# A change to a kernel

A Trainium2 kernel in Tile. Each change is traced through the code before it is run; then its result is given, and at the end why.

## The inputs

From the reference program:

~~~python
kernel_name = 'mk_sandwich_d1_jaxref_r4_4ece8e'
~~~

The reference program's inputs, by name, type and shape:

~~~text
L0_attn_x: float32 [16, 512, 256]
L0_attn_in_proj_w: float32 [1288, 256]
L0_attn_conv_w: float32 [768, 4]
L0_attn_conv_b: float32 [768]
L0_attn_dt_bias: float32 [8]
L0_attn_A_log: float32 [8]
L0_attn_D: float32 [8]
L0_attn_norm_w: float32 [512]
L0_attn_out_proj_w: float32 [256, 512]
L0_ffn_W1: float32 [1024, 256]
L0_ffn_b1: float32 [1024]
L0_ffn_W2: float32 [256, 1024]
L0_ffn_b2: float32 [256]
~~~

## The kernel

This version passes the check below.

~~~python
from contextlib import ExitStack
import concourse.bass as bass
import concourse.tile as tile
from concourse import mybir
from concourse.masks import make_identity
from concourse._compat import with_exitstack
F32 = mybir.dt.float32
BF16 = mybir.dt.bfloat16
AF = mybir.ActivationFunctionType
ALU = mybir.AluOpType
AX = mybir.AxisListType
PSUM = bass.MemoryType.PSUM
P = 128
L = 512
NC = L // P
DM = 256
DI = 512
NST = 128
NH = 8
HD = 64
CONV = DI + 2 * NST
NCV = CONV // P
DPROJ = 2 * DI + 2 * NST + NH
NJ = DI // P
FF = 1024
NF = FF // P
EPS = 1e-5
ATANH = [
    0.12144778747160243, 0.10715370454912052, 0.14308298362334984, 0.1999944417776,
    0.333333377501784,
]
@with_exitstack
def mamba_ffn_kernel(
    ctx: ExitStack,
    tc: tile.TileContext,
    x: bass.AP,
    w_in: bass.AP,
    conv_w: bass.AP,
    conv_b: bass.AP,
    dt_bias: bass.AP,
    a_log: bass.AP,
    d_skip: bass.AP,
    norm_w: bass.AP,
    w_out: bass.AP,
    w1: bass.AP,
    b1: bass.AP,
    w2: bass.AP,
    b2: bass.AP,
    out: bass.AP,
):
    nc = tc.nc
    NB = x.shape[0]
    const = ctx.enter_context(tc.tile_pool(name="const", bufs=1))
    io = ctx.enter_context(tc.tile_pool(name="io", bufs=3))
    sa = ctx.enter_context(tc.tile_pool(name="sa", bufs=2))
    three = ctx.enter_context(tc.tile_pool(name="three", bufs=3))
    one = ctx.enter_context(tc.tile_pool(name="one", bufs=1))
    big = ctx.enter_context(tc.tile_pool(name="big", bufs=5))
    sb = ctx.enter_context(tc.tile_pool(name="sb", bufs=2))
    small = ctx.enter_context(tc.tile_pool(name="small", bufs=3))
    dram = ctx.enter_context(tc.tile_pool(name="dram", bufs=2, space=bass.MemoryType.DRAM))
    ps_a = ctx.enter_context(tc.tile_pool(name="ps_a", bufs=4, space=PSUM))
    ps_tr = ctx.enter_context(tc.tile_pool(name="ps_tr", bufs=2, space=PSUM))
    ps_c = ctx.enter_context(tc.tile_pool(name="ps_c", bufs=2, space=PSUM))
    xin = {}
    def load_x(b):
        xt = io.tile([P, NC, DM], F32, tag="xin", name=f"xin_{b}")
        nc.sync.dma_start(xt, x[b].rearrange("(c p) d -> p c d", p=P))
        xin[b] = xt
    load_x(0)
    ident = const.tile([P, P], F32)
    make_identity(nc, ident)
    ones = const.tile([P, P], F32)
    nc.gpsimd.memset(ones, 1.0)
    incl = const.tile([P, P], F32)
    nc.gpsimd.affine_select(
        out=incl, in_=ones, compare_op=ALU.is_ge, fill=0.0, base=0,
        pattern=[[1, P]], channel_multiplier=-1,
    )
    after = const.tile([P, P], F32)
    nc.gpsimd.affine_select(
        out=after, in_=ones, compare_op=ALU.is_gt, fill=0.0, base=0,
        pattern=[[-1, P]], channel_multiplier=1,
    )
    mhalf = const.tile([P, NC], F32)
    nc.gpsimd.memset(mhalf, -0.5)
    win_sb = const.tile([P, 2, DI + CONV], F32)
    win_v = w_in.rearrange("(k p) n -> p k n", p=P)
    nc.sync.dma_start(win_sb[:, :, DI:], win_v[:, :, DI : DI + CONV])
    cw_sb = const.tile([P, NCV, 4], F32)
    nc.scalar.dma_start(cw_sb, conv_w)
    cb_sb = const.tile([P, NCV], F32)
    nc.scalar.dma_start(cb_sb, conv_b)
    wdt_sb = const.tile([P, 2, 32], F32)
    nc.gpsimd.memset(wdt_sb, 0.0)
    nc.sync.dma_start(wdt_sb[:, :, 0:NH], win_v[:, :, DI + CONV :])
    load_x(1)
    nc.sync.dma_start(win_sb[:, :, 0:DI], win_v[:, :, 0:DI])
    load_x(2)
    dtb = const.tile([P, NH], F32)
    nc.scalar.dma_start(dtb, dt_bias.partition_broadcast(P))
    alog = const.tile([P, NH], F32)
    nc.scalar.dma_start(alog, a_log.partition_broadcast(P))
    dsk = const.tile([P, NJ], F32)
    for q in range(2):
        nc.scalar.dma_start(
            dsk[q * HD : (q + 1) * HD, :],
            d_skip.rearrange("(j q) -> q j", q=2)[q].partition_broadcast(HD),
        )
    nw_sb = const.tile([P, DI // P], F32)
    nc.scalar.dma_start(nw_sb, norm_w)
    b1_sb = const.tile([P, NF], F32)
    nc.scalar.dma_start(b1_sb, b1)
    b2_sb = const.tile([P, DM], F32)
    nc.scalar.dma_start(b2_sb, b2.partition_broadcast(P))
    wo_sb = const.tile([P, DI // P, DM], F32)
    nc.sync.dma_start(wo_sb, w_out.rearrange("(k p) n -> p k n", p=P))
    w1_in = one.tile([P, NF, L], F32, tag="hT", name="w1_in")
    w1_sb = w1_in[:, 0 : 2 * FF // L, :].rearrange("p f t -> p (f t)").rearrange(
        "p (k n) -> p k n", k=2
    )
    nc.sync.dma_start(w1_sb, w1.rearrange("(k p) n -> p k n", p=P))
    w1_bf = const.tile([P, 2, FF], BF16)
    w2_sb = const.tile([P, NF, DM], F32)
    nc.sync.dma_start(w2_sb, w2.rearrange("(k p) n -> p k n", p=P))
    negA = const.tile([P, NH], F32)
    nc.scalar.activation(negA, alog, AF.Exp)
    nc.vector.tensor_scalar_mul(negA, negA, -1.0)
    x3p_0 = one.tile([P, 3, 2, L], BF16, tag="x3p", name="low_2")
    ternaries = {
        1: (w1_sb, w1_in[:, 4:8, :].rearrange("p f t -> p (f t)"), w1_bf),
        2: (w2_sb, x3p_0.rearrange("p j k t -> p (j k t)")[:, 0 : 4 * L], w2_sb),
    }
    halves = {}
    def scales(n):
        if n == 1:
            for k in range(DI // P):
                nc.scalar.activation(
                    wo_sb[:, k, :], wo_sb[:, k, :], AF.Copy, scale=nw_sb[:, k : k + 1]
                )
        w, low, _ = ternaries[n]
        part = small.tile([P, 1], F32, tag="tpart", name=f"tpart_{n}")
        flat = w.rearrange("p k n -> p (k n)")
        nc.scalar.activation(low, flat, AF.Abs, accum_out=part)
        yield 2.0
        tot = ps_tr.tile([P, 512], F32, tag="tr", name=f"ttot_{n}")
        nc.tensor.matmul(tot[:, 0:1], ones, part, start=True, stop=True)
        half = const.tile([P, 1], F32, name=f"thalf_{n}")
        nc.vector.tensor_scalar(half, tot[:, 0:1], 1.0 / (DM * FF), 1e-8, ALU.mult, ALU.max)
        nc.vector.tensor_scalar_mul(half, half, 0.5)
        nhalf = const.tile([P, 1], F32, name=f"tnhalf_{n}")
        nc.vector.tensor_scalar_mul(nhalf, half, -1.0)
        for j in range(4):
            at = slice(j * 512, (j + 1) * 512)
            nc.gpsimd.tensor_scalar(low[:, at], flat[:, at], nhalf, None, ALU.is_lt)
        halves[n] = half
        yield 1.0
    def ternary(n):
        w, low, dst = ternaries[n]
        flat, to = w.rearrange("p k n -> p (k n)"), dst.rearrange("p k n -> p (k n)")
        for j in range(4):
            at = slice(j * 512, (j + 1) * 512)
            nc.vector.scalar_tensor_tensor(
                to[:, at], flat[:, at], halves[n], low[:, at], ALU.is_gt, ALU.subtract
            )
            yield 1.0
    class Norm:
        def __init__(self, src, name):
            self.src = src
            self.st = small.tile([P, NC, 6], F32, tag="st", name=f"st_{name}")
            self.mv = small.tile([P, NC, 2], F32, tag="mv", name=f"mv_{name}")
            self.rs = small.tile([P, NC], F32, tag="rs", name=f"rs_{name}", bufs=4)
            self.off = small.tile([P, NC], F32, tag="off", name=f"off_{name}", bufs=6)
        def stats(self, *chunks):
            for c in chunks:
                nc.vector.bn_stats(self.st[:, c, :], self.src[:, c, :])
                nc.vector.bn_aggr(self.mv[:, c, :], self.st[:, c, :])
        def scale(self, lo, hi):
            rs = self.rs[:, lo:hi]
            nc.vector.tensor_scalar_add(rs, self.mv[:, lo:hi, 1], EPS)
            nc.gpsimd.tensor_tensor(rs, rs, mhalf[:, lo:hi], ALU.pow)
        def offset(self, lo, hi):
            nc.vector.tensor_scalar_mul(self.off[:, lo:hi], self.mv[:, lo:hi, 0], -1.0)
            self.scale(lo, hi)
            nc.gpsimd.tensor_tensor(
                self.off[:, lo:hi], self.off[:, lo:hi], self.rs[:, lo:hi], ALU.mult
            )
        def shift(self, lo, hi, more=None):
            self.scale(lo, hi)
            nc.gpsimd.tensor_tensor(
                self.off[:, lo:hi], self.mv[:, lo:hi, 0], self.rs[:, lo:hi], ALU.mult
            )
            if more is not None:
                nc.gpsimd.tensor_tensor(
                    self.off[:, lo:hi], self.off[:, lo:hi], more[:, lo:hi], ALU.add
                )
        def normal(self, dst, *chunks):
            for c in chunks:
                nc.scalar.activation(
                    dst[:, c, :], self.src[:, c, :], AF.Identity,
                    bias=self.off[:, c : c + 1], scale=self.rs[:, c : c + 1],
                )
        def apply(self, dst, *chunks):
            for c in chunks:
                nc.vector.tensor_scalar(
                    dst[:, c, :], self.src[:, c, :], self.rs[:, c : c + 1],
                    self.off[:, c : c + 1], ALU.mult, ALU.subtract,
                )
    def transposed(dst, src, name):
        for k in range(2):
            pt = ps_tr.tile([P, 512], F32, tag="tr", name=f"pt_{name}_{k}")
            for c in range(NC):
                nc.tensor.transpose(
                    pt[:, c * P : (c + 1) * P], src[:, c, k * P : (k + 1) * P], ident
                )
            nc.scalar.copy(dst[:, k, :], pt)
    def heads(t):
        return t.rearrange("p (h d) -> p h d", h=NH)
    def stage_a(b, kinds, lag=1):
        x1, x1T = normed.pop(b)
        xbc = sa.tile([P, NCV, L], F32, tag="xbc", name=f"xbc_{b}")
        zs = three.tile([P, NJ, L], F32, tag="zs", name=f"zs_{b}")
        dt = sa.tile([P, NC, NH], F32, tag="dt", name=f"dt_{b}")
        seqs[b] = dict(x1=x1, dt=dt, xbc=xbc, zs=zs)
        late = []
        def block(m):
            pm = ps_a.tile([P, L], F32, tag="a", name=f"pm_{b}_{m}")
            for k in range(2):
                nc.tensor.matmul(
                    pm, win_sb[:, k, DI + m * P : DI + (m + 1) * P], x1T[:, k, :],
                    start=(k == 0), stop=(k == 1),
                )
            cv = sb.tile([P, L], F32, tag="cv", name=f"cv_{b}_{m}", bufs=3)
            nc.scalar.activation(cv, pm, AF.Copy, scale=cw_sb[:, m, 3:4])
            for j in range(1, 4):
                nc.vector.scalar_tensor_tensor(
                    cv[:, j:], pm[:, 0 : L - j], cw_sb[:, m, 3 - j : 4 - j], cv[:, j:],
                    ALU.mult, ALU.add,
                )
            late.append(
                lambda: nc.scalar.activation(
                    xbc[:, m, :], cv, AF.Silu, bias=cb_sb[:, m : m + 1]
                )
            )
            if len(late) > lag:
                late.pop(0)()
        def z_block(j):
            pz = ps_a.tile([P, L], F32, tag="a", name=f"pz_{b}_{j}")
            for k in range(2):
                nc.tensor.matmul(
                    pz, win_sb[:, k, j * P : (j + 1) * P], x1T[:, k, :],
                    start=(k == 0), stop=(k == 1),
                )
            nc.scalar.activation(zs[:, j, :], pz, AF.Silu)
        def dt_rows():
            pq = ps_a.tile([P, L], F32, tag="a", name=f"pq_{b}")
            for k in range(2):
                for c in range(NC):
                    nc.tensor.matmul(
                        pq[32 * c : 32 * (c + 1), 0:P], wdt_sb[:, k, :],
                        x1T[:, k, c * P : (c + 1) * P], start=(k == 0), stop=(k == 1),
                    )
            rows = small.tile([P, P], F32, tag="dtr", name=f"dtr_{b}", bufs=1)
            nc.scalar.copy(rows, pq[:, 0:P])
            return rows
        def dt_turned(rows):
            pq = ps_a.tile([P, L], F32, tag="a", name=f"pqt_{b}")
            nc.tensor.transpose(pq[:, 0:P], rows, ident)
            nc.vector.tensor_tensor(
                dt, pq[:, 0:P].rearrange("p (c h) -> p c h", c=NC)[:, :, 0:NH],
                dtb.unsqueeze(1).to_broadcast([P, NC, NH]), ALU.add,
            )
            neg = small.tile([P, NC * NH], F32, tag="sp_n", name=f"sp_n_{b}", bufs=2)
            df = dt.rearrange("p c h -> p (c h)")
            nc.vector.scalar_tensor_tensor(neg, df, -1.0, df, ALU.mult, ALU.min)
            nc.vector.tensor_scalar_min(neg, neg, -1e-7)
            seqs[b]["neg"] = neg
        blocks, zs_left = list(range(NCV)), list(range(NJ))
        for kind in kinds:
            if kind == "b":
                block(blocks.pop(0))
                yield 1.72
            elif kind == "z":
                z_block(zs_left.pop(0))
                yield 1.72
            elif kind == "d":
                rows = dt_rows()
                yield 0.6
            else:
                dt_turned(rows)
                yield 0.3
        seqs[b].update(late=late, block=block)
    def stage_a5(b):
        seqs[b].pop("block")(NCV - 1)
        yield 1.72
    def stage_a6(b):
        for act in seqs[b].pop("late"):
            act()
        yield 0.1
    def stage_a1(b):
        late = seqs[b]["late"]
        while late:
            late.pop()()
        yield from stage_sil(b)
    def stage_sil(b):
        s = seqs[b]
        s["sil"] = small.tile([P, NC * NH], F32, tag="sp_s", name=f"sp_s_{b}", bufs=1)
        nc.scalar.activation(s["sil"], s["neg"], AF.Silu)
        yield 0.1
    def stage_a0(b):
        norm = Norm(xin[b], f"a{b}")
        norm.stats(0, 1)
        yield 0.2
        norm.stats(2, 3)
        norm.offset(0, NC)
        yield 0.4
        x1 = three.tile([P, NC, DM], F32, tag="x1", name=f"x1_{b}")
        norm.normal(x1, 0, 1, 2, 3)
        normed[b] = x1
        yield 0.4
    def stage_t0(b):
        x1 = normed[b]
        x1T = one.tile([P, 2, L], F32, tag="x1T", name=f"x1T_{b}")
        transposed(x1T, x1, f"a{b}")
        normed[b] = x1, x1T
        yield 0.9
    def stage_a2(b):
        W = NC * NH
        dt, neg, sil = seqs[b]["dt"], seqs[b].pop("neg"), seqs[b].pop("sil")
        df = dt.rearrange("p c h -> p (c h)")
        z = small.tile([P, W], F32, tag="sp_z", name=f"sp_z_{b}", bufs=1)
        nc.vector.scalar_tensor_tensor(z, neg, 2.0, sil, ALU.mult, ALU.subtract)
        nc.vector.reciprocal(z, z)
        nc.vector.tensor_mul(z, z, sil)
        e = small.tile([P, W], F32, tag="sp_e", name=f"sp_e_{b}", bufs=1)
        nc.vector.tensor_mul(e, z, z)
        yield 0.15
        acc = small.tile([P, W], F32, tag="sp_a", name=f"sp_a_{b}", bufs=1)
        nc.vector.tensor_scalar_mul(acc, e, ATANH[0])
        for k in ATANH[1:3]:
            nc.vector.scalar_tensor_tensor(acc, acc, k, e, ALU.add, ALU.mult)
        yield 0.15
        for k in ATANH[3:]:
            nc.vector.scalar_tensor_tensor(acc, acc, k, e, ALU.add, ALU.mult)
        yield 0.15
        nc.vector.scalar_tensor_tensor(acc, acc, 1.0, z, ALU.add, ALU.mult)
        nc.vector.tensor_scalar_max(df, df, 0.0)
        nc.vector.scalar_tensor_tensor(df, acc, 2.0, df, ALU.mult, ALU.add)
        a = small.tile([P, NC, NH], F32, tag="a", name=f"a_{b}")
        nc.vector.tensor_tensor(a, dt, negA.unsqueeze(1).to_broadcast([P, NC, NH]), ALU.mult)
        yield 0.25
        yield from sums_of(b, a)
    def sums_of(b, a):
        W = NC * NH
        af = a.rearrange("p c h -> p (c h)")
        pd = ps_tr.tile([P, 512], F32, tag="tr", name=f"pd_{b}")
        for i, tri in enumerate((after, ones)):
            nc.tensor.matmul(pd[:, i * W : (i + 1) * W], tri, af, start=True, stop=True)
        nc.tensor.matmul(pd[0:W, 2 * W : 2 * W + P], af, incl, start=True, stop=True)
        sums = small.tile([P, 2, W], F32, tag="sums", name=f"sums_{b}")
        pc = pd[0:W, 2 * W : 2 * W + P]
        cum = small.tile([W, P], F32, tag="cum", name=f"cum_{b}", bufs=1)
        nc.scalar.copy(cum, pc)
        nc.vector.tensor_copy(sums.rearrange("p i w -> p (i w)"), pd[:, 0 : 2 * W])
        raw = dram.tile([W, P], F32, tag="raw", name=f"raw_{b}")
        nc.sync.dma_start(raw, cum)
        seqs[b].update(sums=sums, cum=cum, raw=raw)
        yield 0.15
        turned = pd[:, 2 * W + P : 3 * W + P]
        nc.tensor.transpose(turned, cum, ident[0:W, 0:W])
        cums = small.tile([P, W], F32, tag="cums", name=f"cums_{b}", bufs=2)
        nc.vector.tensor_copy(cums, turned)
        seqs[b].update(cums=cums)
        yield 0.15
    def stage_b0(b):
        s = seqs[b]
        s["dec"] = small.tile([P, 2, NC, NH], F32, tag="dec", name=f"dec_{b}")
        nc.scalar.activation(
            s["dec"].rearrange("p i c h -> p (i c h)"), s["sums"].rearrange("p i w -> p (i w)"),
            AF.Exp,
        )
        ecum = small.tile([NC * NH, P], F32, tag="ecum", name=f"ecum_{b}", bufs=1)
        nc.scalar.activation(ecum, s.pop("cum"), AF.Exp)
        s["way"] = dram.tile([NC * NH, P], F32, tag="way", name=f"way_{b}")
        nc.sync.dma_start(s["way"], ecum)
        yield 0.1
    def stage_d(b):
        s = seqs[b]
        s["ct"] = one.tile([P, NC - 1, NH, P], F32, tag="ct", name=f"ct_{b}")
        nc.sync.dma_start(
            s["ct"].rearrange("p c h t -> p (c h t)"),
            s.pop("way")[NH:, :].rearrange("w t -> (w t)").partition_broadcast(P),
        )
        yield 0.1
    def stage_e(b):
        s = seqs[b]
        xbc, ct = s["xbc"], s["ct"]
        for c in range(1, NC):
            nc.gpsimd.tensor_tensor(
                ct[:, c - 1], ct[:, c - 1],
                xbc[:, 5, c * P : (c + 1) * P].unsqueeze(1).to_broadcast([P, NH, P]), ALU.mult,
            )
            yield 0.7 if c == 1 else 0.15
    def stage_r(b, *chunks):
        mts = seqs[b].setdefault("mts", [])
        for c in chunks:
            mt = big.tile([P, NH, P], F32, tag="mt", name=f"mt_{b}_{c}")
            nc.sync.dma_start(
                mt.rearrange("p h t -> p (h t)"),
                seqs[b]["raw"][c * NH : (c + 1) * NH, :].rearrange("h t -> (h t)")
                .partition_broadcast(P),
            )
            mts.append(mt)
            yield 0.1
    def stage_s_v(b, *chunks):
        s = seqs[b]
        for c in chunks:
            mt = s["mts"][c]
            for h in range(NH):
                nc.vector.tensor_scalar(
                    mt[:, h, :], mt[:, h, :], s["cums"][:, c * NH + h : c * NH + h + 1], 0.0,
                    ALU.subtract, ALU.min,
                )
                if h % 2 == 1:
                    yield 0.25
    def stage_s(b, *chunks):
        s = seqs[b]
        for c in chunks:
            mt = s["mts"][c]
            for h in range(NH):
                nc.scalar.activation(
                    mt[:, h, :], mt[:, h, :], AF.Relu,
                    bias=s["cums"][:, c * NH + h : c * NH + h + 1], scale=-1.0,
                )
                if h % 2 == 1:
                    yield 0.25
    def stage_b1(b, *chunks, sign=-1.0):
        for c in chunks:
            mt = seqs[b]["mts"][c]
            nc.scalar.activation(mt, mt, AF.Exp, scale=sign)
            yield 0.1
    def stage_b2(b):
        s = seqs[b]
        dt, xbc, zs, dec, mts = s["dt"], s["xbc"], s["zs"], s["dec"], s["mts"]
        ct = s["ct"]
        def over_d(t):
            return t.unsqueeze(2).to_broadcast([P, NH, HD])
        s["rms"] = small.tile([P, NC], F32, tag="rms", name=f"rms_{b}")
        sq = small.tile([P, NC, P], F32, tag="sq", name=f"sq_{b}", bufs=1)
        def squares(c, y):
            nc.scalar.activation(y, zs[:, :, c * P : (c + 1) * P], AF.Square)
            nc.gpsimd.tensor_tensor(y[:, 0:2, :], y[:, 0:2, :], y[:, 2:4, :], ALU.add)
            nc.gpsimd.tensor_tensor(sq[:, c, :], y[:, 0, :], y[:, 1, :], ALU.add)
        def root(lo, hi):
            pss = ps_tr.tile([P, 512], F32, tag="tr", name=f"pss_{b}_{lo}")
            for c in range(lo, hi):
                nc.tensor.matmul(
                    pss[:, c : c + 1], sq[:, c, :], ones[:, 0:1], start=True, stop=True
                )
            rms = s["rms"][:, lo:hi]
            nc.vector.tensor_scalar(rms, pss[:, lo:hi], 1.0 / DI, EPS, ALU.mult, ALU.add)
            nc.gpsimd.tensor_tensor(rms, rms, mhalf[:, lo:hi], ALU.pow)
        def prepare(c):
            n = f"{b}_{c}"
            tok = slice(c * P, (c + 1) * P)
            px = ps_a.tile([P, 512], F32, tag="a", name=f"px_{n}")
            for m in range(4):
                nc.tensor.transpose(px[:, m * P : (m + 1) * P], xbc[:, m, tok], ident)
            xdt = sb.tile([P, DI], F32, tag="xdt", name=f"xdt_{n}")
            nc.vector.tensor_tensor(heads(xdt), heads(px), over_d(dt[:, c, :]), ALU.mult)
            pg = ps_tr.tile([P, 512], F32, tag="tr", name=f"pg_{n}")
            nc.tensor.matmul(pg[:, 0:P], xbc[:, 4, tok], xbc[:, 5, tok], start=True, stop=True)
            nc.tensor.transpose(pg[:, P : 2 * P], xbc[:, 4, tok], ident)
            cbt = pg[:, 0:P]
            nc.vector.tensor_tensor(cbt, cbt, incl, ALU.mult)
            bT = xend = None
            if c < NC - 1:
                bT = sb.tile([P, P], F32, tag="bT", name=f"bT_{n}")
                nc.vector.tensor_copy(bT, pg[:, P : 2 * P])
                xend = sb.tile([P, DI], F32, tag="xend", name=f"xend_{n}")
                nc.gpsimd.tensor_tensor(
                    heads(xend), heads(xdt), over_d(dec[:, 0, c, :]), ALU.mult
                )
            nc.vector.tensor_tensor(
                mts[c], mts[c], cbt.unsqueeze(1).to_broadcast([P, NH, P]), ALU.mult
            )
            return xdt, bT, xend
        state = None
        ready = prepare(0)
        yield 0.8
        ready_1 = prepare(1)
        yield 0.8
        for c in range(NC):
            n = f"{b}_{c}"
            tok = slice(c * P, (c + 1) * P)
            xdt, bT, xend = ready
            if c < NC - 1:
                pst = ps_a.tile([P, DI], F32, tag="a", name=f"pst_{n}")
                nc.tensor.matmul(pst, bT, xend, start=True, stop=True)
                if c == 0:
                    nstate = sb.tile([P, DI], F32, tag="state", name=f"state_{n}")
                    nc.scalar.copy(nstate, pst)
                else:
                    nstate = decayed
                    nc.vector.tensor_tensor(nstate, pst, nstate, ALU.add)
                yield 0.9
            py = ps_a.tile([P, NJ, P], F32, tag="a", name=f"py_{n}")
            for j in range(NJ):
                for h in (2 * j, 2 * j + 1):
                    nc.tensor.matmul(
                        py[h % 2 * HD : (h % 2 + 1) * HD, j, :], xdt[:, h * HD : (h + 1) * HD],
                        mts[c][:, h, :], start=True, stop=(c == 0),
                    )
                if c == 0:
                    continue
                for h in (2 * j, 2 * j + 1):
                    nc.tensor.matmul(
                        py[h % 2 * HD : (h % 2 + 1) * HD, j, :], state[:, h * HD : (h + 1) * HD],
                        ct[:, c - 1, h, :], start=False, stop=True,
                    )
            if c + 1 < NC - 1:
                decayed = sb.tile([P, DI], F32, tag="state", name=f"state_{b}_{c + 1}")
                nc.gpsimd.tensor_tensor(
                    heads(decayed), heads(nstate), over_d(dec[:, 1, c + 1, :]), ALU.mult
                )
            y = sb.tile([P, NJ, P], F32, tag="yt", name=f"y_{n}")
            for j in range(NJ):
                nc.vector.scalar_tensor_tensor(
                    y[:, j, :], xbc[:, j, tok], dsk[:, j : j + 1], py[:, j, :],
                    ALU.mult, ALU.add,
                )
            nc.gpsimd.tensor_tensor(zs[:, :, tok], y, zs[:, :, tok], ALU.mult)
            yield 1.1 if c == 0 else 2.2
            ready = ready_1
            if c + 2 < NC:
                ready_1 = prepare(c + 2)
                yield 0.8
            if c == NC - 1:
                yield 0.5
            squares(c, y)
            state = nstate
        yield 0.9
        root(0, NC - 1)
        s.update(root=lambda: root(NC - 1, NC))
    def stage_c1(b):
        s = seqs[b]
        g, x1 = s["zs"], s["x1"]
        att = one.tile([P, NC, DM], F32, tag="att", name=f"att_{b}")
        rms = s["rms"]
        last = b == NB - 1
        if last:
            x2 = io.tile([P, NC, DM], F32, tag="xin", name=f"x2_{b}")
            rests = io.tile([P, NC, DM], F32, tag="xin", name=f"rests_{b}")
            rests = rests.rearrange("p c d -> p (c d)").rearrange("p (k t) -> p k t", k=2)
        else:
            x2 = one.tile([P, NC, DM], F32, tag="x2", name=f"x2_{b}")
        x3 = one.tile([P, NC, DM], F32, tag="att", name=f"x3_{b}")
        norm_c, norm_f = Norm(att, f"c{b}"), Norm(x2, f"f{b}")
        def second_stream(lo, hi):
            for c in range(lo, hi):
                nc.vector.scalar_tensor_tensor(
                    x2[:, c, :], att[:, c, :], norm_c.rs[:, c : c + 1], xin[b][:, c, :],
                    ALU.mult, ALU.add,
                )
                norm_f.stats(c)
            norm_f.offset(lo, hi)
        yield 0.05
        for c in range(NC):
            if last:
                po = ps_a.tile([P, L], F32, tag="a", name=f"po_{b}_{c}")
            else:
                po = ps_c.tile([P, L], F32, tag="c", name=f"po_{b}_{c}")
            for k in range(NJ):
                nc.tensor.matmul(
                    po[:, 0:DM], g[:, k, c * P : (c + 1) * P], wo_sb[:, k, :],
                    start=(k == 0), stop=(k == NJ - 1),
                )
            if c == 2:
                s.pop("root")()
            nc.vector.scalar_tensor_tensor(
                att[:, c, :], po[:, 0:DM], rms[:, c : c + 1], x1[:, c, :], ALU.mult, ALU.add
            )
            norm_c.stats(c)
            if c % 2 == 1:
                norm_c.shift(c - 1, c + 1)
            if c == 3:
                second_stream(0, 2)
                second_stream(2, 4)
                if b + 3 < NB:
                    load_x(b + 3)
            yield (0.1, 0.07, 0.01, 0.33)[c]
        norm_f.normal(x3, 0, 1, 2, 3)
        yield 0.22
        if not last:
            rests = one.tile([P, 2, L], F32, tag="o", name=f"rests_{b}")
        x3p = one.tile([P, 3, 2, L], BF16, tag="x3p", name=f"x3p_{b}")
        for k in range(2):
            pt = ps_tr.tile([P, 512], F32, tag="tr", name=f"pt_f{b}_{k}")
            for c in range(NC):
                nc.tensor.transpose(
                    pt[:, c * P : (c + 1) * P], x3[:, c, k * P : (k + 1) * P], ident
                )
            nc.scalar.copy(x3p[:, 0, k, :], pt)
            nc.vector.tensor_sub(rests[:, k, :], pt, x3p[:, 0, k, :])
        yield 0.12
        for k in range(2):
            nc.scalar.copy(x3p[:, 1, k, :], rests[:, k, :])
            nc.gpsimd.tensor_sub(x3p[:, 2, k, :], rests[:, k, :], x3p[:, 1, k, :])
        s.update(x2=x2, x3p=x3p, shift=norm_c.off)
    def stage_c2(b):
        s = seqs.pop(b)
        x2, x3p, shift = s["x2"], s["x3p"], s["shift"]
        hT = one.tile([P, NF, L], F32, tag="hT", name=f"hT_{b}")
        def passes(ph, f, lo, hi):
            for j in range(lo, hi):
                for k in range(2):
                    nc.tensor.matmul(
                        ph, w1_bf[:, k, f * P : (f + 1) * P], x3p[:, j, k, :],
                        start=(j == 0 and k == 0), stop=(j == 2 and k == 1),
                    )
        def bent(ph, f):
            nc.scalar.activation(hT[:, f, :], ph, AF.Gelu, bias=b1_sb[:, f : f + 1])
        phs = [ps_c.tile([P, L], F32, tag="c", name=f"ph_{b}_{f}") for f in range(2)]
        for f in range(2):
            passes(phs[f], f, 0, 2)
            yield 0.86
        for f in range(2):
            passes(phs[f], f, 2, 3)
            bent(phs[f], f)
            yield 0.44
        for f in range(2, NF):
            ph = ps_c.tile([P, L], F32, tag="c", name=f"ph_{b}_{f}")
            passes(ph, f, 0, 3)
            bent(ph, f)
            yield 1.3
        o = one.tile([P, NC, DM], F32, tag="o", name=f"o_{b}")
        norm_o = Norm(o, f"o{b}")
        def finish(lo, hi):
            norm_o.apply(o, *range(lo, hi))
            nc.gpsimd.tensor_tensor(o[:, lo:hi], o[:, lo:hi], x2[:, lo:hi], ALU.add)
            nc.sync.dma_start(
                out[b].rearrange("(c p) d -> p c d", p=P)[:, lo:hi], o[:, lo:hi]
            )
        for c in range(NC):
            pf = ps_c.tile([P, L], F32, tag="c", name=f"pf_{b}_{c}")
            for f in range(NF):
                nc.tensor.matmul(
                    pf[:, 0:DM], hT[:, f, c * P : (c + 1) * P], w2_sb[:, f, :],
                    start=(f == 0), stop=(f == NF - 1),
                )
                if f % 2 == 1 and f < NF - 1:
                    yield 0.86
            nc.vector.tensor_tensor(o[:, c, :], pf[:, 0:DM], b2_sb, ALU.add)
            norm_o.stats(c)
            if b == NB - 1:
                norm_o.shift(c, c + 1, shift)
                finish(c, c + 1)
                yield 0.86
                continue
            if c % 2 == 1:
                norm_o.shift(c - 1, c + 1, shift)
            if c == 2:
                finish(0, 2)
            yield 0.86
        if b < NB - 1:
            endings.append(lambda: finish(2, 4))
    def chain(*stages):
        for st in stages:
            yield from st
    def interleave(*streams):
        live = [[g, w, lo, hi, 0.0] for g, w, lo, hi in streams]
        while live:
            at = [lo + (hi - lo) * done / w for _, w, lo, hi, done in live]
            i = at.index(min(at))
            step = next(live[i][0], None)
            if step is None:
                live.pop(i)
            else:
                live[i][4] += step
    def ending():
        while endings:
            endings.pop()()
        yield 0.1
    seqs = {}
    normed = {}
    endings = []
    E_WORK = 1.0
    A0_WORK, T0_WORK, A_WORK, A2_WORK, B2_WORK = 1.0, 0.9, 18.1, 1.0, 14.9
    C1_WORK, C2_WORK = 1.0, 24.2
    FIRST, SECOND, BESIDE = "bdbtbzbzbzbz", "bdbtzbzbzbzb", "bbdtzbzbzbz"
    ordered = {
        mybir.EngineType.PE, mybir.EngineType.Activation, mybir.EngineType.Pool,
        mybir.EngineType.DVE,
    }
    def run(stage):
        for _ in stage:
            pass
    with tc.manual_schedule(engines=ordered):
        interleave(
            (
                chain(stage_a0(0), stage_t0(0), stage_a(0, FIRST, 2)),
                A0_WORK + T0_WORK + A_WORK, 0.0, 1.0,
            ),
            (stage_a0(1), A0_WORK, 0.04, 0.28),
            (chain(stage_sil(0), stage_a2(0)), 0.1 + A2_WORK, 0.42, 0.72),
            (stage_r(0, 0, 1, 2, 3), 0.4, 0.73, 0.74),
            (scales(1), 3.0, 0.55, 0.8),
            (stage_s(0, 0), 1.0, 0.94, 0.99),
        )
        run(stage_t0(1))
        run(stage_a6(0))
        interleave(
            (stage_a(1, SECOND), A_WORK, 0.0, 0.8),
            (chain(stage_s_v(0, 2, 3), ternary(1)), 6.0, 0.0, 0.01),
            (stage_s(0, 1), 1.0, 0.03, 0.04),
            (stage_b0(0), 0.1, 0.05, 0.051),
            (stage_d(0), 0.1, 0.051, 0.052),
            (stage_b1(0, 0, 1), 0.2, 0.052, 0.053),
            (stage_b1(0, 2, 3, sign=1.0), 0.2, 0.053, 0.054),
            (stage_b2(0), B2_WORK, 0.12, 0.86),
            (chain(stage_sil(1), stage_a2(1)), 0.1 + A2_WORK, 0.25, 0.47),
            (stage_e(0), E_WORK, 0.3, 0.6),
            (stage_r(1, 0), 0.1, 0.48, 0.481),
            (stage_r(1, 1), 0.1, 0.5, 0.501),
            (stage_a0(2), A0_WORK, 0.5, 0.75),
            (scales(2), 3.0, 0.55, 0.7),
            (stage_s(1, 0), 1.0, 0.6, 0.65),
            (stage_s(1, 1), 1.0, 0.7, 0.75),
            (stage_r(1, 2), 0.1, 0.66, 0.661),
            (stage_r(1, 3), 0.1, 0.82, 0.821),
            (stage_t0(2), T0_WORK, 0.81, 0.83),
            (stage_a6(1), 0.1, 0.84, 0.841),
            (stage_b0(1), 0.1, 0.9, 0.901),
            (stage_b1(1, 0, 1), 0.2, 0.902, 0.903),
            (stage_s(1, 2), 1.0, 0.92, 0.95),
            (stage_b1(1, 2), 0.1, 0.96, 0.961),
            (stage_d(1), 0.1, 0.962, 0.963),
        )
        for i in range(1, NB - 1):
            interleave(
                (ending(), 0.1, 0.0, 0.01),
                *([(ternary(2), 4.0, 0.1, 0.7)] if i == 1 else []),
                *([(stage_a6(i), 0.1, 0.12, 0.13)] if i > 1 else []),
                (stage_a(i + 1, BESIDE, 2), A_WORK - 1.72, 0.0, 1.0),
                (chain(stage_s(i, 3), stage_b1(i, 3)), 1.1, 0.0, 0.01),
                (stage_c1(i - 1), C1_WORK, 0.0, 1.0),
                (stage_e(i), E_WORK, 0.32, 1.0),
            )
            run(stage_a1(i + 1))
            second = [
                (stage_r(i + 1, 0, 1), 0.2, 0.365, 0.37),
                (stage_s(i + 1, 0), 1.0, 0.44, 0.49),
                (stage_b0(i + 1), 0.1, 0.5, 0.51),
                (stage_b1(i + 1, 0), 0.1, 0.515, 0.52),
                (stage_s(i + 1, 1), 1.0, 0.53, 0.61),
                (stage_b1(i + 1, 1), 0.1, 0.62, 0.63),
                (stage_r(i + 1, 2), 0.1, 0.63, 0.64),
                (stage_s(i + 1, 2), 1.0, 0.72, 0.8),
                (stage_b1(i + 1, 2), 0.1, 0.81, 0.82),
                (stage_r(i + 1, 3), 0.1, 0.82, 0.83),
            ]
            second.append((stage_c2(i - 1), C2_WORK, 0.02, 1.0))
            second.append((stage_b2(i), B2_WORK, 0.0, 0.98))
            second.append((stage_a2(i + 1), A2_WORK, 0.08, 0.36))
            second.append((stage_a5(i + 1), 1.7, 0.58, 0.66))
            second.append((stage_d(i + 1), 0.1, 0.92, 0.93))
            if i + 2 < NB:
                second.append((stage_a0(i + 2), A0_WORK, 0.6, 0.9))
                second.append((stage_t0(i + 2), T0_WORK, 0.94, 0.97))
            interleave(*second)
        run(stage_s(NB - 1, 3))
        run(stage_b1(NB - 1, 3))
        run(stage_a6(NB - 1))
        interleave(
            (ending(), 0.1, 0.0, 0.01),
            (stage_c1(NB - 2), C1_WORK, 0.0, 0.235),
            (stage_e(NB - 1), E_WORK, 0.03, 0.16),
            (stage_b2(NB - 1), B2_WORK, -0.02, 0.4),
            (stage_c2(NB - 2), C2_WORK, 0.235, 0.98),
            (stage_c1(NB - 1), C1_WORK, 0.42, 0.9),
        )
        interleave((ending(), 0.1, 0.05, 0.06), (stage_c2(NB - 1), C2_WORK, 0.0, 1.0))
def kernel(
    L0_attn_x, L0_attn_in_proj_w, L0_attn_conv_w, L0_attn_conv_b, L0_attn_dt_bias, L0_attn_A_log,
    L0_attn_D, L0_attn_norm_w, L0_attn_out_proj_w, L0_ffn_W1, L0_ffn_b1, L0_ffn_W2, L0_ffn_b2,
):
    import numpy as np
    import concourse.bacc as bacc
    from concourse.bass_utils import run_bass_kernel_spmd
    def columns(v):
        return np.asarray(v).reshape(-1, P).T
    laid_out = {
        "x": L0_attn_x,
        "w_in": np.asarray(L0_attn_in_proj_w).T,
        "conv_w": np.asarray(L0_attn_conv_w).reshape(NCV, P, 4).transpose(1, 0, 2),
        "conv_b": columns(L0_attn_conv_b),
        "dt_bias": L0_attn_dt_bias,
        "a_log": L0_attn_A_log,
        "d_skip": L0_attn_D,
        "norm_w": columns(L0_attn_norm_w),
        "w_out": np.asarray(L0_attn_out_proj_w).T,
        "w1": np.asarray(L0_ffn_W1).T,
        "b1": columns(L0_ffn_b1),
        "w2": np.asarray(L0_ffn_W2).T,
        "b2": L0_ffn_b2,
    }
    nc = bacc.Bacc("TRN2", target_bir_lowering=False, num_devices=1)
    arrays, args = {}, []
    for name, v in laid_out.items():
        v = np.ascontiguousarray(v)
        arrays[f"in_{name}"] = v
        args.append(
            nc.dram_tensor(f"in_{name}", v.shape, mybir.dt.from_np(v.dtype), kind="ExternalInput").ap()
        )
    shape = arrays["in_x"].shape
    args.append(nc.dram_tensor("out_0", shape, F32, kind="ExternalOutput").ap())
    with tile.TileContext(nc) as tc:
        mamba_ffn_kernel(tc, *args)
    r = run_bass_kernel_spmd(nc, [arrays], core_ids=[0])
    return r.results[0]["out_0"]
~~~

## The check

Each version is built for the chip and then run in the instruction-level simulator with its race detector on. The run must end, and the outputs must be finite and agree with the reference within bounds. A version can fail by a data race, a semaphore race, a deadlock, NaN or inf, wrong values, a read of memory that it has not written, or a refusal by the build. The simulator fills memory that was never written with NaN and refuses most reads of bytes that still belong to an earlier tile. Tile gives a tile its slot at its first write; tiles of one tag take their slots in the order in which the code first writes them, while other ready work may be reordered; a deadlock over slots is found when the kernel is built.

## Change 1, to the kernel above

~~~diff
--- before.py
+++ after.py
@@ -705,25 +705,21 @@
             (chain(stage_sil(0), stage_a2(0)), 0.1 + A2_WORK, 0.42, 0.72),
             (stage_r(0, 0, 1, 2, 3), 0.4, 0.73, 0.74),
             (scales(1), 3.0, 0.55, 0.8),
-            (stage_s(0, 0), 1.0, 0.94, 0.99),
         )
-        run(stage_t0(1))
-        run(stage_a6(0))
+        for stage in (
+            stage_t0(1), stage_a6(0), stage_s_v(0, 1, 2, 3), ternary(1), stage_s(0, 0), stage_b0(0),
+            stage_d(0), stage_b1(0, 0),
+        ):
+            run(stage)
         interleave(
             (stage_a(1, SECOND), A_WORK, 0.0, 0.8),
-            (chain(stage_s_v(0, 2, 3), ternary(1)), 6.0, 0.0, 0.01),
-            (stage_s(0, 1), 1.0, 0.03, 0.04),
-            (stage_b0(0), 0.1, 0.05, 0.051),
-            (stage_d(0), 0.1, 0.051, 0.052),
-            (stage_b1(0, 0, 1), 0.2, 0.052, 0.053),
-            (stage_b1(0, 2, 3, sign=1.0), 0.2, 0.053, 0.054),
-            (stage_b2(0), B2_WORK, 0.12, 0.86),
+            (stage_b1(0, 1, 2, 3, sign=1.0), 0.3, 0.02, 0.03),
+            (stage_b2(0), B2_WORK, 0.1, 0.86),
             (chain(stage_sil(1), stage_a2(1)), 0.1 + A2_WORK, 0.25, 0.47),
             (stage_e(0), E_WORK, 0.3, 0.6),
             (stage_r(1, 0), 0.1, 0.48, 0.481),
             (stage_r(1, 1), 0.1, 0.5, 0.501),
             (stage_a0(2), A0_WORK, 0.5, 0.75),
-            (scales(2), 3.0, 0.55, 0.7),
             (stage_s(1, 0), 1.0, 0.6, 0.65),
             (stage_s(1, 1), 1.0, 0.7, 0.75),
             (stage_r(1, 2), 0.1, 0.66, 0.661),
@@ -739,7 +735,7 @@
         for i in range(1, NB - 1):
             interleave(
                 (ending(), 0.1, 0.0, 0.01),
-                *([(ternary(2), 4.0, 0.1, 0.7)] if i == 1 else []),
+                *([(chain(scales(2), ternary(2)), 7.0, 0.04, 0.72)] if i == 1 else []),
                 *([(stage_a6(i), 0.1, 0.12, 0.13)] if i > 1 else []),
                 (stage_a(i + 1, BESIDE, 2), A_WORK - 1.72, 0.0, 1.0),
                 (chain(stage_s(i, 3), stage_b1(i, 3)), 1.1, 0.0, 0.01),
~~~

### Trace

1. The diff, hunk by hunk.
 - First interleave: `stage_s(0, 0)` leaves (tag `mt`, Activation).
 - Between the interleaves, eight stages now run in sequence: `stage_t0(1)`, `stage_a6(0)`, `stage_s_v(0, 1, 2, 3)`, `ternary(1)`, `stage_s(0, 0)`, `stage_b0(0)`, `stage_d(0)`, `stage_b1(0, 0)`. Tags include `x1T`, `tr`, `mt`, `dec`, `ecum`, `way`, `ct`.
 - Second interleave: chunk 1 moves from `stage_s` to `stage_s_v`; one `stage_b1(0, 1, 2, 3, sign=1.0)` replaces two; `stage_b2(0)` starts at 0.1 instead of 0.12; `scales(2)` leaves.
 - Loop, i == 1: `chain(scales(2), ternary(2))`, work 7.0, window 0.04 to 0.72. Tags `x3p`, `tr`, `tpart`.

2. Does every relocated stage find its Python state? `interleave` runs until `live` is empty, so the first one exhausts `stage_a0(1)` (sets `normed[1]`), `stage_a2(0)` (sets `sums`, `cum`, `raw`, `cums`), `stage_r` (four tiles in `mts`) and `scales(1)` (sets `halves[1]`). The stages are generators, so building the tuple evaluates nothing early; `run` drains them in tuple order. `stage_b0(0)` pops `cum` and sets `way` before `stage_d(0)` pops it. All names are present.

3. Do the signs match chunk by chunk? `stage_s` forms relu(cums - cum), and `stage_b1` with the default applies exp(-1 * that), which is exp(min(cum - cums, 0)). `stage_s_v` forms min(cum - cums, 0) directly, so it needs `sign=1.0`. After the change, chunk 0 goes through `stage_s` and then `stage_b1(0, 0)` with -1.0, while chunks 1, 2, 3 go through `stage_s_v` and then sign 1.0. Each chunk is subtracted once and exponentiated once. The operands are SBUF fp32 with a [P, 1] pointer scalar, legal on the Vector engine.

4. Is every exponential issued before `prepare` multiplies `mts[c]`? Chunk 0 is finished before the second interleave opens. The three steps of the combined `stage_b1` sit at 0.02, 0.0233, 0.0267. `stage_b2(0)` advances 0.76/14.9 = 0.0510 per unit: `prepare(0)` at 0.1, `prepare(1)` at 0.141, `prepare(2)` at done 3.6 → 0.284, `prepare(3)` at 7.5 → 0.483. All come after.

5. The earlier start of `stage_b2(0)` raises another question: does a `ct` read now precede its scaling by `stage_e(0)`? `stage_e` acts at 0.3, then 0.3 + 0.3·0.7 = 0.51, then 0.555. The `py` steps that read `ct[:, c - 1]` are at done 5.3 → 0.370 (c=1), 9.2 → 0.569 (c=2), 11.4 → 0.681 (c=3). Thus 0.3 < 0.370, 0.51 < 0.569 and 0.555 < 0.681. The c=2 gap is narrow, but `at.index(min(at))` takes steps strictly by position, so the order holds.

6. Slots of `mt`, `bufs=5`. Sequence 0 fills four; `mt_1_0` at 0.48 takes the fifth. `mt_1_1` at 0.5 needs `mt_0_0`, last read by `py` c=0 at done 2.5 → 0.2275. `mt_1_2` at 0.66 needs `mt_0_1`, last read at 0.370. `mt_1_3` at 0.82 needs `mt_0_2`, last read at 0.569. Every slot's previous readers are earlier in issue order, so no cycle forms here.

7. Single-buffer tags around the new sequence. `x1T_1` is first written after `stage_a(0)` issued its last matmul on `x1T_0`. `ct_0` is the first `ct`; `ct_1` at 0.962 follows the last `ct_0` read at 0.681. `ecum_1` at 0.9 follows the DMA of `ecum_0`. `cv` has three slots: `stage_a(0)` with lag 2 leaves two pending Silu calls, and `stage_a6(0)` issues them before `stage_a(1)` writes a new `cv`.

8. The moved `scales(2)`: does its `low` still own the `x3p` slot when used? `x3p_0 = one.tile(..., name="low_2")` shares tag `x3p`, `bufs=1`, with the tile written at the end of `stage_c1(0)`. `low_2`'s first write is now `nc.scalar.activation(low, flat, AF.Abs, accum_out=part)` in the i == 1 interleave. Chain positions: done 0 → 0.04 (Abs), 2 → 0.234 (total, comparisons), 3 → 0.331, 4 → 0.429, 5 → 0.526, 6 → 0.623 (last `ternary` read). `stage_c1(0)` yields 0.05, 0.1, 0.07, 0.01, 0.33, 0.22, which sum to 0.78, and only then writes `x3p[:, 0, k, :]`. Position 0.78 exceeds 0.623: `low_2` is written first and its last reader is issued before the next tile needs the slot. Reversed, this would have been a slot deadlock or a refused read, of which only the deadlock fits, since a tile keeps its slot until its last reader has run; the margin is about 0.16.

9. Values of `ternary(2)`: `chain` finishes `scales(2)` first, so `halves[2]` exists and `low` has been rewritten from absolute values to 0/1 flags before `ALU.subtract` uses it. `w2_sb` is overwritten in place only after Abs and all four Pool comparisons are issued, and the dependency on the same tile orders the Vector writes. Its consumer `stage_c2(0)` lies in a later interleave. The n == 1 branch that scales `wo_sb` is untouched, so `wo_sb` is ready for `stage_c1(0)`. Should `half` and `nhalf` share one slot across n, `thalf_1`'s last reader is `ternary(1)`, issued long before.

10. PSUM tag `tr`, two slots. `ttot_2` at 0.234 is written and read within one step, and the i == 1 interleave has no tile held across a yield on that tag; `stage_c1` uses its `pt` tiles within a step. In the second interleave, `pd_1` is held from 0.41 to 0.44 (`stage_a2(1)` steps). The shifted `prepare` calls at 0.284 and 0.483 fall outside it. `root` lands at 0.1 + 0.051·15.0 = 0.865, after the two `stage_t0(2)` tiles at 0.81. Tag `a` tiles are consumed in the step that fills them. The memset-free matmul into `tot[:, 0:1]` has `start=True`, matching the Trainium skill's PSUM page rule that the first matmul of a group clear its bits.

11. Weighing: the sizes and tags do not grow, signs pair with their form, and every moved read follows its write. The riskiest access is the late use of `low_2` in the single `x3p` slot; it is closed by the `yield 0.22` in `stage_c1`, which puts the next tile's first write at 0.78, past the chain's last read at 0.623. The forecast is a pass.

Verdict before the run: it passes the check (chance of passing: 92 in 100).

### Result

The version passed the check. It also gave the right result on a Trainium2 chip.

## Why change 1 passed

A near version deadlocked:

~~~text
DeadlockException: Deadlock detected!
Tile xin_4_1539 (needed by I-1540, InstDMACopy from kernel.py::68) is waiting for a slot of tag 'xin' of pool 'io' (bufs=3); all of that tag's slots are held by xin_1_114, xin_2_117, xin_3_902.
Tile x3p_0_960 (needed by I-966, InstTensorCopy from kernel.py::603) is waiting for a slot of tag 'x3p' of pool 'one' (bufs=1); all of that tag's slots are held by low_2_142.
Tile pg_1_0_1008 (needed by I-1009, InstMatmult from kernel.py::472) is waiting for a slot of tag 'tr' of pool 'ps_tr' (bufs=2); all of that tag's slots are held by pt_f0_0_961, pt_f0_1_968.
[cut]
~~~

From that version to this one:

~~~diff
--- before.py
+++ after.py
@@ -736,5 +736,5 @@
             interleave(
                 (ending(), 0.1, 0.0, 0.01),
-                *([(chain(scales(2), ternary(2)), 7.0, 0.1, 0.9)] if i == 1 else []),
+                *([(chain(scales(2), ternary(2)), 7.0, 0.04, 0.72)] if i == 1 else []),
                 *([(stage_a6(i), 0.1, 0.12, 0.13)] if i > 1 else []),
                 (stage_a(i + 1, BESIDE, 2), A_WORK - 1.72, 0.0, 1.0),
~~~

The easiest place to break is the single slot of tag `x3p` (pool `one`, `bufs=1`). `low_2` takes it at its first write in `scales(2)`, which this change moves beside `stage_c1(0)`; `x3p_0` is first written there too. By the code's `ordered` set under `tc.manual_schedule`, `interleave` positions fix the order on Activation and Vector.

`stage_c1` reaches `x3p` after yields 0.05 + 0.1 + 0.07 + 0.01 + 0.33 + 0.22 = 0.78. The last `ternary` step has 6 of 7 units done. With window `0.04, 0.72` it falls at 0.04 + 0.68·6/7 = 0.623, so the last read of `low` is queued before the new tile's first write.

With `0.1, 0.9` it falls at 0.1 + 0.8·6/7 = 0.786, after 0.78. The message then has `x3p_0_960` wait for the slot held by `low_2_142`. `nc.vector.tensor_sub(rests...)` needs that tile and stands on the Vector queue ahead of the last `ternary` read that would free `low_2`: a cycle. The window is the only differing line. The `pg_1_0_1008` wait, on slots held by `pt_f0_0_961` and `pt_f0_1_968`, likely follows from it, as does the `xin` wait. The message shows the one slot still held by `low_2`; that a tile keeps its slot until its last reader has run is the rule this reading rests on.

The trace in hindsight. Step 8 decided it: it found the shared `x3p` slot and recounted as 0.623 against 0.78, a margin of 0.157. Its conditional, "Reversed, this would have been a slot deadlock or a refused read", is borne out by the near version as a deadlock, with 0.786 against 0.78. The pass does not show whether `half` and `nhalf` share a slot across n, which step 9 left open; it shows only that neither case did harm here. The chip run gave the right result.

To carry over. When work that borrows a `bufs=1` slot is moved beside the stage that next writes that tag, compute the interleave position of the borrower's last read and of the next tile's first write from the yields and the window; here 0.623 against 0.78 builds and 0.786 against 0.78 deadlocks.
